# Two graph-network layers with attention, expert, convolution and key-retrieval blocks on 1250 nodes

A Trainium2 kernel in Tile, and a series of changes to it. Each change is traced through the code, then its result is given.

The kernel keeps the 1250 nodes, padded to 1280, as ten tiles of 128 partitions and works through its blocks with tile pools that are opened and closed in turn. Edges are handled in groups of eight columns of 128: equal keys are summed by matmuls, reduced on VectorE into `tot` and added to the DRAM table `adj` by indirect transfers, with manual dependencies between consecutive groups. TensorE writes its products to PSUM tiles, among them those of the tags "mm", "acc" and "tr", and VectorE or ScalarE copies them out. In the block `l1`, `adjT` holds source nodes in its rows and target nodes in its columns; its column sums give the degree factors, and `X` receives the pooled-attention product, the normalised aggregate and the bias. Dependencies between accesses, and slot reuse within a tag, order the engines.

## The inputs

The reference program's inputs, by name, type and shape:

~~~text
x: float32 [1250, 512]
src: int32 [40000]
dst: int32 [40000]
edge_attr_8: float32 [40000, 8]
L0_gnn_Wq: float32 [512, 512]
L0_gnn_bq: float32 [512]
L0_gnn_Wk: float32 [512, 512]
L0_gnn_bk: float32 [512]
L0_gnn_Wv: float32 [512, 512]
L0_gnn_bv: float32 [512]
L0_gnn_Wo: float32 [512, 512]
L0_gnn_bo: float32 [512]
L0_gnn_ln_att_g: float32 [512]
L0_gnn_ln_att_b: float32 [512]
L0_gnn_ln_ff_g: float32 [512]
L0_gnn_ln_ff_b: float32 [512]
L0_gnn_W1: float32 [1024, 512]
L0_gnn_b1: float32 [1024]
L0_gnn_W2: float32 [512, 1024]
L0_gnn_b2: float32 [512]
L0_mix_Wq: float32 [512, 8, 64]
L0_mix_bq: float32 [8, 64]
L0_mix_Wk: float32 [512, 8, 64]
L0_mix_bk: float32 [8, 64]
L0_mix_Wv: float32 [512, 8, 64]
L0_mix_bv: float32 [8, 64]
L0_mix_Wo: float32 [8, 64, 512]
L0_mix_bo: float32 [512]
L0_mix_ln1_scale: float32 [512]
L0_mix_ln1_bias: float32 [512]
L0_mix_W1: float32 [512, 256]
L0_mix_b1: float32 [256]
L0_mix_W2: float32 [256, 512]
L0_mix_b2: float32 [512]
L0_mix_ln2_scale: float32 [512]
L0_mix_ln2_bias: float32 [512]
L0_ffn_ln_g: float32 [512]
L0_ffn_ln_b: float32 [512]
L0_ffn_Wq: float32 [512, 512]
L0_ffn_Wk: float32 [512, 512]
L0_ffn_Wv: float32 [512, 512]
L0_ffn_Wo: float32 [512, 512]
L0_ffn_qn_g: float32 [64]
L0_ffn_kn_g: float32 [64]
L0_ffn_gate_W: float32 [512, 8]
L0_ffn_gate_b: float32 [8]
L0_ffn_W1: float32 [8, 512, 256]
L0_ffn_b1: float32 [8, 256]
L0_ffn_W2: float32 [8, 256, 512]
L0_ffn_b2: float32 [8, 512]
L1_gnn_W_gcn: float32 [512, 512]
L1_gnn_b_gcn: float32 [512]
L1_gnn_W_dense: float32 [512, 512]
L1_gnn_b_dense: float32 [512]
L1_mix_w_qkv: float32 [1536, 512]
L1_mix_w_proj: float32 [512, 512]
L1_mix_b_proj: float32 [512]
L1_mix_w_q: float32 [8, 64]
L1_mix_w_k: float32 [8, 64]
L1_ffn_w_q: float32 [512, 512]
L1_ffn_keys: float32 [8, 256, 2, 32]
L1_ffn_weight_down_embed: float32 [8192, 512]
L1_ffn_weight_up_embed: float32 [8192, 512]
~~~

## The kernel

This version passes the check below. Parts that the changes do not touch are left out, as marked.

~~~python
import math
from contextlib import ExitStack
import numpy as np
import concourse.bass as bass
import concourse.tile as tile
from concourse import mybir
from concourse.masks import make_identity
from concourse._compat import with_exitstack
F32 = mybir.dt.float32
BF16 = mybir.dt.bfloat16
I32 = mybir.dt.int32
U32 = mybir.dt.uint32
AF = mybir.ActivationFunctionType
OP = mybir.AluOpType
AX = mybir.AxisListType
PSUM = bass.MemoryType.PSUM
DRAM = bass.MemoryType.DRAM
SYNC = mybir.DependencyInfo(mybir.DependencyClass.Sync, mybir.DependencyReason.DATA)
P = 128
N = 1250
NP = 1280
NT = NP // P
TAIL = N - (NT - 1) * P
C = 512
KC = C // P
H = 8
D = C // H
E = 40000
EF = E // P
EC = EF + 1
EREM = E - EF * P
G = 8
CH = H + 1
NKEY = NP * NP
NG = -(-EC // G)
NROW = NKEY + (G + 1) * P
BIG = 1.0e30
LOWEST = -3.0e38
WSHIFT = 40.0
CHUNKS = ((0, 512), (512, 512), (1024, 256))
GROUPS = ((0, 4), (4, 4), (8, 2))
NEXP = 8
TOPK = 16
NKEYS = 256
COLS = {}
# ... lines 46 to 51 left out
NCOL = sum(n for _, n in COLS.values())
MIX_ROWS = ("mix_bk", "mix_bv", "mix_bo", "ln1_s", "ln1_b", "mix_b2", "ln2_s", "ln2_b")
GNN_ROWS = ("gnn_bv", "gnn_bo", "gnn_b2")
L1_ROWS = ("dense_b", "proj_b")
@with_exitstack
def tile_gps_layers(ctx: ExitStack, tc: tile.TileContext, a, out):
    nc = tc.nc
    const = ctx.enter_context(tc.tile_pool(name="const", bufs=1))
    s_psum = ctx.enter_context(ExitStack())
    psum = s_psum.enter_context(tc.tile_pool(name="psum", bufs=1, space=PSUM))
    dram = ctx.enter_context(tc.tile_pool(name="dram", bufs=1, space=DRAM))
    def ps_mm(shape=(P, 512), name="mm"):
        return psum.tile(list(shape), F32, tag="mm", bufs=4, name=name)
    def ps_acc(shape=(P, 512), name="acc"):
        return psum.tile(list(shape), F32, tag="acc", bufs=2, name=name)
    def ps_tr(shape=(P, 512), name="tr"):
        return psum.tile(list(shape), F32, tag="tr", bufs=2, name=name)
    ident = const.tile([P, P], F32, name="ident")
    make_identity(nc, ident)
    ones = const.tile([P, P], F32, name="ones")
    nc.vector.memset(ones, 1.0)
    diff = const.tile([P, P], F32, name="diff")
    nc.gpsimd.iota(diff, pattern=[[1, P]], base=0, channel_multiplier=-1,
                   allow_small_or_imprecise_dtypes=True)
    tri_t = const.tile([P, P], F32, name="tri_t")
    nc.vector.tensor_scalar(tri_t, diff, 0.0, None, op0=OP.is_ge)
    identb = const.tile([P, P], BF16, name="identb")
    nc.vector.tensor_copy(identb, ident)
    onesb = const.tile([P, P], BF16, name="onesb")
    nc.vector.memset(onesb, 1.0)
    cspread = const.tile([P, 2, P], F32, name="cspread")
    nc.vector.memset(cspread, 0.0)
    for i in range(2):
        for e in range(2):
            r = 64 * i + 32 * e
            nc.vector.memset(cspread[r:r + 1, i, e * D:(e + 1) * D], 1.0)
    cmask = const.tile([P, P], F32, name="cmask")
    nc.vector.tensor_scalar(cmask, diff, 0.0, -BIG, op0=OP.is_gt, op1=OP.mult)
    cols = const.tile([P, NCOL], F32, name="cols")
    nc.scalar.dma_start(cols, a["cols"])
    def col(name, j=0, n=1, p0=0, p1=P):
        c0 = COLS[name][0] + j
        return cols[p0:p1, c0:c0 + n]
    def rows_bc(pool, src, n, width=C, name="rows", eng=nc.sync):
        t = pool.tile([P, n, width], F32, name=name)
        eng.dma_start(t.rearrange("p r c -> p (r c)"),
                          bass.AP(tensor=src.tensor, offset=src.offset, ap=[[0, P], [1, n * width]]))
        return t
    def load_w(pool, name, kc, n, tag="w", bufs=None, eng=nc.sync):
        t = pool.tile([P, kc, n], F32, tag=tag, name=name, bufs=bufs)
        eng.dma_start(t, a[name].rearrange("(c p) o -> p c o", p=P))
        return t
    def rsqrt(pool, v, shape, eps, name, tag="rs"):
        w = pool.tile(shape, F32, tag=tag + "w", name=name + "w")
        nc.vector.tensor_scalar_add(w, v, eps)
        s = pool.tile(shape, F32, tag=tag + "s", name=name + "s")
        nc.scalar.activation(s, w, AF.Sqrt)
        r = pool.tile(shape, F32, tag=tag + "r", name=name + "r")
        nc.vector.reciprocal(r, s)
        nc.vector.tensor_mul(s, r, r)
        nc.vector.tensor_mul(s, s, w)
        nc.vector.tensor_scalar(s, s, -0.5, 1.5, op0=OP.mult, op1=OP.add)
        nc.vector.tensor_mul(r, r, s)
        return r
    def norm_stats(pool, x_t, eps, name):
        st = pool.tile([P, 6], F32, tag="ln_st", name=name + "st")
        nc.vector.bn_stats(st, x_t)
        mv = pool.tile([P, 2], F32, tag="ln_mv", name=name + "mv")
        nc.vector.bn_aggr(mv, st)
        return mv[:, 0:1], rsqrt(pool, mv[:, 1:2], [P, 1], eps, name)
    def norm(pool, dst, x_t, eps, name):
        m, r = norm_stats(pool, x_t, eps, name)
        nc.vector.tensor_scalar(dst, x_t, m, r, op0=OP.subtract, op1=OP.mult)
    def norm_affine(pool, dst, x_t, eps, g, b, name):
        m, r = norm_stats(pool, x_t, eps, name)
        nc.vector.scalar_tensor_tensor(dst, x_t, m, g, op0=OP.subtract, op1=OP.mult)
        nc.vector.scalar_tensor_tensor(dst, dst, r, b, op0=OP.mult, op1=OP.add)
    def transposed(dst, tiles, t, gain=None, shift=None):
        ps = ps_tr((P, KC, P))
        for c in range(KC):
            nc.tensor.transpose(ps[:, c, :], tiles[:, c * P:(c + 1) * P], ident)
        to = dst[:, :, t * P:(t + 1) * P]
        if gain is None:
            nc.any.tensor_copy(to, ps)
        else:
            for c in range(KC):
                nc.vector.tensor_scalar(to[:, c, :], ps[:, c, :], col(gain, c), col(shift, c),
                                        op0=OP.mult, op1=OP.add)
    def mm(ps, pairs):
        for i, (l, r) in enumerate(pairs):
            nc.tensor.matmul(ps, lhsT=l, rhs=r, start=i == 0, stop=i == len(pairs) - 1)
    def node_mm(ps, xT, t, w, n0=0, n1=C):
        mm(ps, [(xT[:, c, t * P:(t + 1) * P], w[:, c, n0:n1]) for c in range(xT.shape[1])])
    def chan_mm(ps, w, m, xT, c0, cn):
        mm(ps, [(w[:, c, m * P:(m + 1) * P], xT[:, c, c0:c0 + cn]) for c in range(xT.shape[1])])
    adj = dram.tile([NROW, CH], F32, name="adj")
    key_d = dram.tile([EC, P], F32, name="key_d")
    cnt_d = dram.tile([NP, NP], F32, name="cnt_d")
    q_d = dram.tile([P, KC, NP], F32, name="q_d")
    xm_d = dram.tile([NP, C], F32, name="xm_d")
    xb_d = dram.tile([NP, C], F32, name="xb_d")
    x1_d = dram.tile([NP, C], F32, name="x1_d")
    s_xn = ctx.enter_context(ExitStack())
    pxn = s_xn.enter_context(tc.tile_pool(name="xn", bufs=1, side="right"))
    xn = pxn.tile([P, NT, C], F32, tag="xn", name="xn")
    s_edge = ctx.enter_context(ExitStack())
    pe = s_edge.enter_context(tc.tile_pool(name="edge", bufs=1, side="right"))
    s_tmp = ctx.enter_context(ExitStack())
    ptmp = s_tmp.enter_context(tc.tile_pool(name="edgetmp", bufs=1, side="right"))
    zrow = ptmp.tile([P, 1800], F32, name="zrow")
# ... lines 162 to 168 left out
    def edge_column(name, src, width, dt, fill):
        t = ptmp.tile([P, EC, width] if width > 1 else [P, EC], dt, name=name)
        nc.vector.memset(t[:, EF], fill) if width > 1 else nc.vector.memset(t[:, EF:EC], fill)
        nc.scalar.dma_start(t[:, :EF], src[0:EF * P].rearrange(
            "(p j) k -> p j k" if width > 1 else "(p j) -> p j", j=EF))
        tail = src[EF * P:E]
        nc.scalar.dma_start(t[:EREM, EF] if width > 1 else t[:EREM, EF:EC],
                          tail if width > 1 else tail[:, None])
        return t
# ... lines 178 to 180 left out
    spare_i = pe.tile([P, G + 1], I32, name="spare_i")
    nc.gpsimd.iota(spare_i, pattern=[[P, G + 1]], base=NKEY, channel_multiplier=1)
    spare = pe.tile([P, G + 1], F32, name="spare")
    nc.vector.tensor_copy(spare, spare_i)
    key = pe.tile([P, EC], F32, name="key")
    srcf = pe.tile([P, EC], F32, name="srcf")
# ... lines 187 to 195 left out
    for c0 in range(0, EC, P):
# ... lines 197 to 199 left out
        kt = ptmp.tile([P, P], F32, tag="kt", name="kt", bufs=2)
        nc.vector.tensor_copy(kt[:cn], ps[:cn, :])
        nc.scalar.dma_start(key_d[c0:c0 + cn, :], kt[:cn])
    mx = pe.tile([P, H], F32, name="mx")
# ... lines 204 to 206 left out
    mxt = pe.tile([H, 1], F32, name="mxt")
# ... lines 208 to 215 left out
    w3 = pe.tile([P, EC, W3], BF16, name="w3")
# ... lines 217 to 223 left out
    upto = pe.tile([P, G, P], BF16, name="upto")
# ... lines 225 to 227 left out
    pew = s_edge.enter_context(tc.tile_pool(name="edgew", bufs=2, side="right"))
    scattered = []
    def scatter_edges():
        for c0 in range(0, EC, G):
            g = min(G, EC - c0)
            kr = pew.tile([P, G * P], F32, name="kr")
            queue = nc.scalar if c0 < 2 * G else nc.sync
            queue.dma_start(kr[:, :g * P],
                            bass.AP(tensor=key_d.tensor, offset=key_d.offset + c0 * P, ap=[[0, P], [1, g * P]]))
            cnt = pew.tile([P, G], F32, name="before")
            acc = ps_acc((P, G, W3), name="pairs")
            for c in range(g):
                n = (c + 1) * P
                eq = pew.tile([P, G * P], BF16, name="eq", bufs=3)
                nc.vector.scalar_tensor_tensor(
                    eq[:, :n], kr[:, :n], key[:, c0 + c:c0 + c + 1],
                    upto[:, G - 1 - c:, :].rearrange("p c x -> p (c x)"), op0=OP.is_equal, op1=OP.mult,
                    accum_out=cnt[:, c:c + 1])
                for k in range(c + 1):
                    nc.tensor.matmul(acc[:, k, :], lhsT=eq[:, k * P:(k + 1) * P], rhs=w3[:, c0 + c, :],
                                     start=c == 0, stop=c == g - 1, skip_group_check=True)
            tot = pew.tile([P, G, CH], F32, name="tot", bufs=NG)
            nc.vector.tensor_reduce(tot[:, :g], acc[:, :g].rearrange("p c (t n) -> p c n t", t=3),
                                    axis=AX.X, op=OP.add)
            row = pew.tile([P, G], F32, name="row")
            nc.vector.scalar_tensor_tensor(row[:, :g], cnt[:, :g], 1.0, keyrel[:, c0:c0 + g],
                                           op0=OP.is_equal, op1=OP.mult)
            idx = pew.tile([P, G], I32, name="idx", bufs=NG)
            nc.vector.tensor_tensor(idx[:, :g], row[:, :g], spare[:, :g], op=OP.add)
            prev, cur = (scattered[-1] if scattered else []), []
            for c in range(g):
                st = nc.gpsimd.indirect_dma_start(
                    out=adj, out_offset=bass.IndirectOffsetOnAxis(ap=idx[:, c:c + 1], axis=0),
                    in_=tot[:, c, :], in_offset=None, compute_op=OP.add)
                for x in cur:
                    tc.declare_no_dep(st.ins, x.ins, reason="rows of a group differ")
                for x in prev:
                    tc.add_manual_dep(st.ins, x.ins.name, SYNC, reason="rows of groups may agree")
# ... lines 266 to 269 left out
    def pump(n):
        for _ in range(n):
            next(edges, None)
    with tc.tile_pool(name="mix", bufs=1) as pm, tc.tile_pool(name="mixw", bufs=2) as pw:
        nc.vector.memset(xn[:, NT - 1, :], 0.0)
        for t in range(NT):
            n = TAIL if t == NT - 1 else P
            nc.scalar.dma_start(xn[:n, t, :], a["x"][t * P:t * P + n, :])
        wk = load_w(pm, "L0_mix_Wk", KC, C, bufs=2, eng=nc.scalar)
        wv = load_w(pm, "L0_mix_Wv", KC, C, bufs=2, eng=nc.scalar)
        rows = rows_bc(pm, a["mix_rows"], len(MIX_ROWS), name="mixrows", eng=nc.scalar)
        def row(name):
            return rows[:, MIX_ROWS.index(name), :]
        xnT = pm.tile([P, KC, NP], F32, tag="a", name="xnT")
        def load_x(t):
            x_t = pw.tile([P, C], F32, tag="x_t", name="x_t")
            if t == NT - 1:
                nc.vector.memset(x_t, 0.0)
                nc.sync.dma_start(x_t[:TAIL], a["x"][t * P:N, :])
            else:
                nc.sync.dma_start(x_t, a["x"][t * P:(t + 1) * P, :])
            return x_t
# ... lines 292 to 296 left out
        bqe = pm.tile([P, KC], F32, name="bqe")
# ... lines 298 to 300 left out
        kp = pm.tile([P, NT, C], F32, tag="b", name="kp")
        va = pm.tile([P, NT, H, D + 1], F32, tag="c", name="va")
# ... lines 303 to 314 left out
        qpT = pm.tile([P, KC, NP], F32, tag="d", name="qpT")
# ... lines 316 to 322 left out
        kv = pm.tile([P, KC, 2, D + 1], F32, name="kv")
# ... lines 324 to 337 left out
        h = pm.tile([P, NT, C], F32, tag="b", name="h")
        hT = pm.tile([P, KC, NP], F32, tag="a", name="hT")
        for t in range(NT):
            tc0 = slice(t * P, (t + 1) * P)
            at = pw.tile([P, H, D], F32, tag="at", name="at")
            rden = pw.tile([P, H], F32, tag="rden", name="rden")
# ... lines 344 to 351 left out
            aT = pw.tile([P, KC, P], F32, tag="aT", name="aT")
# ... lines 353 to 361 left out
        hid = pm.tile([P, 2, NP], F32, tag="c", name="hid")
# ... lines 363 to 368 left out
        for t in range(NT):
# ... lines 370 to 372 left out
            f = pw.tile([P, C], F32, tag="f", name="f")
# ... lines 374 to 379 left out
    def shift_row(pool, qt, mx):
        for i in range(2):
            ps = ps_tr((P, 4, P), name="shift")
            for j in range(4):
                nc.tensor.matmul(ps[D:D + 1, j, :], lhsT=mx[:, 4 * i + j:4 * i + j + 1], rhs=ident,
                                 start=True, stop=True)
            nc.scalar.activation(qt[D:D + 1, 4 * i:4 * i + 4, :], ps[D:D + 1], AF.Copy, scale=-1.0)
    def weighted_values(pool, qt, kT, va, groups, weigh, name):
        att = pool.tile([P, H, D], F32, tag="att", name=name)
        n_tiles = sum(n for _, n in groups)
        for i in range(2):
            acc = ps_acc((P, 4, D + 1), name="av")
            for j in range(4):
                hd = 4 * i + j
                done = 0
                for gi, (d0, dn) in enumerate(groups):
# ... lines 396 to 399 left out
                    e = pool.tile([P, 4, P], F32, tag="e", name="e", bufs=3)
# ... lines 401 to 406 left out
            den = pool.tile([P, 4], F32, tag="den", name="den")
            nc.vector.tensor_copy(den, acc[:, :, D])
            nc.vector.scalar_tensor_tensor(den, den, 0.0, den, op0=OP.is_equal, op1=OP.add)
            rden = pool.tile([P, 4], F32, tag="rden", name="rden")
# ... lines 411 to 414 left out
    def half(e):
        return slice(e * D, (e + 1) * D)
    s_gkv = ctx.enter_context(ExitStack())
    pg = s_gkv.enter_context(tc.tile_pool(name="gkv", bufs=1))
    kT = pg.tile([P, KC, NP], F32, name="kT")
    va = pg.tile([P, NT, C], F32, name="gva")
    with tc.tile_pool(name="gqkv", bufs=2) as pq:
# ... lines 422 to 425 left out
        zT = pq.tile([P, KC, NP], F32, name="zT", bufs=1)
        for t in range(NT):
            z = pq.tile([P, C], F32, tag="z", name="z")
            norm(pq, z, xn[:, t, :], 1e-5, "lnz")
            transposed(zT, z, t, "att_g", "att_b")
            xb = pq.tile([P, C], F32, tag="xb", name="xb")
            nc.vector.tensor_tensor(xb, xn[:, t, :], gbv[:, 1, :], op=OP.add)
            nc.scalar.dma_start(xb_d[t * P:(t + 1) * P, :], xb)
        for c0, cn in CHUNKS:
            for m in range(KC):
# ... lines 436 to 440 left out
                qs = pq.tile([P, 512], F32, tag="qs", name="qs", bufs=3)
# ... lines 442 to 453 left out
    SW = 256
    adj_v = adj[0:NKEY, :].rearrange("(d s) c -> d (s c)", s=NP)
    with (tc.tile_pool(name="gatt", bufs=1) as pa, tc.tile_pool(name="gattw", bufs=2) as pw,
          tc.tile_pool(name="gpsum", bufs=1, space=PSUM) as psum):
        def ps_pair(name):
            return psum.tile([P, 2, 512], F32, tag="pair", bufs=2, name=name)
        def ps_one(shape=(P, 512), dt=F32, name="one"):
            return psum.tile(list(shape), dt, tag="one", bufs=1, name=name)
        wo = load_w(pa, "gnn_WoT", KC, C)
        svs = [pa.tile([P, KC, 2, D], BF16, name=f"gsv{i}") for i in range(2)]
        for sv in svs:
            nc.gpsimd.memset(sv, 0.0)
        pick = pa.tile([P, 2, 32], F32, name="pick")
# ... lines 467 to 469 left out
        pid = pa.tile([P, 1], F32, name="pid")
        nc.gpsimd.iota(pid, pattern=[[0, 1]], base=0, channel_multiplier=1,
                       allow_small_or_imprecise_dtypes=True)
        spread = pa.tile([P, KC, P], F32, name="gspread")
# ... lines 474 to 478 left out
        def load_slabs(s0):
            slabs = []
            for d in range(NT):
                sl = pw.tile([P, SW, CH], F32, tag="slab", name="slab", bufs=11)
                ld = nc.sync.dma_start(sl.rearrange("p s c -> p (s c)"),
                                       adj_v[d * P:(d + 1) * P, s0 * CH:(s0 + SW) * CH])
                for x in scattered[-1]:
                    tc.add_manual_dep(ld.ins, x.ins.name, SYNC, reason="all edges are in")
                slabs.append(sl)
            return slabs
        def find_max(s0, slabs):
            q = pw.tile([P, KC, SW], F32, tag="q", name="q")
            nc.scalar.dma_start(q, q_d[:, :, s0:s0 + SW])
            sh = pw.tile([P, KC, SW], BF16, tag="sh", name="sh")
            for i in range(SW // P):
                t = s0 // P + i
                mine = slice(i * P, (i + 1) * P)
                cnt = pa.tile([P, NP], F32, name="cnt")
                none = pw.tile([P, NP], BF16, tag="none", name="none")
                mxc = pw.tile([P, H, len(CHUNKS)], F32, tag="mxc", name="mxc")
                for g, (d0, dn) in enumerate(GROUPS):
# ... lines 500 to 505 left out
                    for m in range(KC):
# ... lines 507 to 510 left out
                        for e in range(2):
                            junk = pw.tile([P, 512], BF16, tag="junk", name="junk")
# ... lines 513 to 517 left out
                mx = pw.tile([P, H], F32, tag="mx", name="mx")
# ... lines 519 to 530 left out
        def attend(s0, slabs, q, sh):
            avs = [psum.tile([P, 2, SW], F32, tag="av", bufs=2, name="av") for _ in range(2)]
            dn = psum.tile([P, SW], F32, tag="dn", bufs=1, name="dn")
            for d in range(0, NT, 2):
                for g in range(2):
                    exs = []
                    for i in range(2):
# ... lines 538 to 549 left out
                        ex = pw.tile([P, 2, SW, 2], F32, tag="ex", name="ex", bufs=3)
# ... lines 551 to 571 left out
            rd = pw.tile([P, SW], F32, tag="rd", name="rd")
# ... lines 573 to 575 left out
            attT = pa.tile([P, KC, SW], F32, name="attT")
            for m in range(KC):
                bc = ps_one(name="bc")
                nc.tensor.matmul(bc[:, :SW], lhsT=spread[:, m, :], rhs=rd, start=True, stop=True)
                bs = pw.tile([P, SW], F32, tag="bs", name="bs")
                nc.scalar.copy(bs, bc[:, :SW])
                nc.vector.tensor_tensor(attT[:, m, :], avs[m // 2][:, m % 2, :], bs, op=OP.mult)
            for i in range(SW // P):
                t = s0 // P + i
                x1 = pw.tile([P, C], F32, tag="x1", name="x1")
# ... lines 586 to 601 left out
    psum = s_psum.enter_context(tc.tile_pool(name="psum2", bufs=1, space=PSUM))
    pxn = ctx.enter_context(tc.tile_pool(name="xn2", bufs=1))
    X = ctx.enter_context(tc.tile_pool(name="X", bufs=1)).tile([P, NT, C], F32, name="X")
    with tc.tile_pool(name="gff", bufs=1) as pf, tc.tile_pool(name="gffw", bufs=2) as pw:
        w1 = load_w(pf, "gnn_W1T", KC, 1024, tag="w1")
        w2 = load_w(pf, "gnn_W2T", 8, C, tag="w2")
        zT = pf.tile([P, KC, NP], F32, name="zT2")
        for t in range(NT):
            nc.sync.dma_start(X[:, t, :], x1_d[t * P:(t + 1) * P, :])
            z = pw.tile([P, C], F32, tag="z", name="z")
            norm(pw, z, X[:, t, :], 1e-5, "lnf")
            transposed(zT, z, t, "ff_g", "ff_b")
        for c0, cn in CHUNKS:
            hT = pw.tile([P, 8, 512], F32, tag="hT", name="hT")
# ... lines 616 to 619 left out
            for t in range(c0 // P, (c0 + cn) // P):
                xm = pw.tile([P, C], F32, tag="xm", name="xm", bufs=3)
# ... lines 622 to 626 left out
    with tc.tile_pool(name="fy", bufs=1) as py:
        yT = py.tile([P, KC, NP], F32, name="yT")
        s_psum.close()
        with (tc.tile_pool(name="fatt", bufs=1) as pf, tc.tile_pool(name="fattw", bufs=2) as pw,
              tc.tile_pool(name="fpsum", bufs=1, space=PSUM) as psum):
            def ps_pair(name):
                return psum.tile([P, 2, 512], F32, tag="pair", bufs=2, name=name)
# ... lines 634 to 636 left out
            gains = pf.tile([P, 2], F32, name="gains")
# ... lines 638 to 641 left out
            hxT = pxn.tile([P, KC, NP], F32, tag="xn", name="hxT")
            qT = pf.tile([P, KC, NP], F32, name="fqT")
            kT = pf.tile([P, KC, NP], F32, name="fkT")
            va = pf.tile([P, NT, C], F32, name="fva")
            sh = pf.tile([P, KC, NP], BF16, name="fsh")
            svs = [pf.tile([P, KC, 2, D], BF16, name=f"fsv{i}") for i in range(2)]
            for sv in svs:
                nc.gpsimd.memset(sv, 0.0)
            def unit_heads(dst, t, w, gain, name):
                ps = psum.tile([P, C], F32, tag="mm", bufs=1, name="mm")
                node_mm(ps, hxT, t, w)
                sq = pw.tile([P, C], F32, tag="sq", name="sq")
                nc.scalar.activation(sq, ps, AF.Square)
                ss = pw.tile([P, H], F32, tag="ss", name="ss")
                nc.vector.tensor_reduce(ss, sq.rearrange("p (h d) -> p h d", h=H), axis=AX.X, op=OP.add)
                r = rsqrt(pw, ss, [P, H], 1e-12, name, tag="l2")
                u = pw.tile([P, H, D], F32, tag="u", name="u")
# ... lines 659 to 666 left out
            for t in range(NT):
                z = pw.tile([P, C], F32, tag="z", name="z")
# ... lines 669 to 682 left out
            def half(e):
                return slice(e * D, (e + 1) * D)
            def find_max(t):
                groups = [(k0, min(512, (t + 1) * P - k0)) for k0 in range(0, (t + 1) * P, 512)]
                ng = len(groups) + 1
                mxc = pw.tile([P, H, ng], F32, tag=f"mxc{ng}", name="mxc")
                for m in range(KC):
                    for i, (k0, kn) in enumerate(groups):
# ... lines 691 to 699 left out
                        if last:
                            for e in range(2):
                                junk = pw.tile([P, P], BF16, tag="junk", name="junk")
# ... lines 703 to 706 left out
                mx = pw.tile([P, H], F32, tag="mx", name="mx")
# ... lines 708 to 713 left out
                pt = psum.tile([P, KC, P], BF16, tag="mm", bufs=1, name="shT")
# ... lines 715 to 717 left out
            def attend(c0, cn):
                attT = pw.tile([P, KC, 512], F32, tag="attT", name="attT", bufs=1)
                jn = (c0 + cn) // P
                for g in range(2):
                    av = [psum.tile([P, 512], F32, tag="av", bufs=2, name="av") for _ in range(2)]
                    dn = psum.tile([P, 512], F32, tag="dn", bufs=1, name="dn")
                    for j in range(jn):
# ... lines 725 to 727 left out
                        for i in range(2):
# ... lines 729 to 736 left out
                            ex = pw.tile([P, 2, 512], F32, tag="ex", name="ex", bufs=4)
                            nc.scalar.activation(ex[:, :, :n], st[:, :, :n], AF.Exp, scale=0.125)
                            if s0 == j * P:
                                nc.vector.scalar_tensor_tensor(
                                    ex[:, :, :P], ex[:, :, :P], 2.0,
                                    tri_t[:, None, :].to_broadcast([P, 2, P]), op0=OP.min, op1=OP.mult)
                            es.append(ex)
                        to = slice(s0 - c0, cn)
                        for i in range(2):
                            for e in range(2):
# ... lines 747 to 749 left out
                        for i in range(2):
                            for e in range(2):
                                r = 64 * i + 32 * e
                                nc.tensor.matmul(dn[r:r + 32, to], lhsT=ones[:, :32], rhs=es[i][:, e, :n],
                                                 start=j == 0, stop=j == jn - 1)
                    rd = pw.tile([P, 512], F32, tag="rd", name="rd")
                    nc.vector.reciprocal(rd[:, :cn], dn[:, :cn])
                    for i in range(2):
                        bc = psum.tile([P, 512], F32, tag="mm", bufs=1, name="bc")
                        nc.tensor.matmul(bc[:, :cn], lhsT=cspread[:, i, :], rhs=rd[:, :cn],
                                         start=True, stop=True)
                        bs = pw.tile([P, 512], F32, tag="bs", name="bs")
                        nc.scalar.copy(bs[:, :cn], bc[:, :cn])
                        nc.vector.tensor_tensor(attT[:, 2 * g + i, :cn], av[i][:, :cn], bs[:, :cn], op=OP.mult)
                for m in range(KC):
                    ps = ps_pair("y")
# ... lines 766 to 771 left out
        psum = s_psum.enter_context(tc.tile_pool(name="psum2", bufs=1, space=PSUM))
        with tc.tile_pool(name="moe", bufs=1) as pf, tc.tile_pool(name="moew", bufs=2) as pw:
            gw = load_w(pf, "L0_ffn_gate_W", KC, NEXP, tag="gw")
            gb = rows_bc(pf, a["L0_ffn_gate_b"], 1, NEXP, name="gb")
            eb2 = pf.tile([NEXP, C], F32, name="eb2")
            nc.sync.dma_start(eb2, a["L0_ffn_b2"])
            gate = pf.tile([P, NT, NEXP], F32, name="gate")
            for t in range(NT):
                ps = ps_tr((P, NEXP))
                node_mm(ps, yT, t, gw, 0, NEXP)
                nc.vector.tensor_tensor(gate[:, t, :], ps, gb[:, 0, :], op=OP.add)
            gr = pf.tile([P, NT], F32, name="gr")
            nc.vector.tensor_reduce(gr, gate, axis=AX.X, op=OP.max)
            nc.vector.tensor_tensor(gate, gate, gr[:, :, None].to_broadcast([P, NT, NEXP]), op=OP.subtract)
            nc.scalar.activation(gate, gate, AF.Exp)
            nc.vector.tensor_reduce(gr, gate, axis=AX.X, op=OP.add)
            nc.vector.reciprocal(gr, gr)
            nc.vector.tensor_tensor(gate, gate, gr[:, :, None].to_broadcast([P, NT, NEXP]), op=OP.mult)
            for t in range(NT):
                ps = ps_tr((P, P))
                nc.tensor.transpose(ps[:NEXP, :], gate[:, t, :], ident)
                gT = pw.tile([NEXP, P], F32, tag="gT", name="gT")
# ... lines 794 to 797 left out
            for e in range(NEXP):
                w1 = pw.tile([P, KC, 256], F32, tag="w1", name="w1", bufs=3)
                nc.sync.dma_start(w1, a["L0_ffn_W1"][e].rearrange("(c p) o -> p c o", p=P))
                w2 = pw.tile([P, 2, C], F32, tag="w2", name="w2", bufs=3)
                nc.sync.dma_start(w2, a["L0_ffn_W2"][e].rearrange("(c p) o -> p c o", p=P))
                for c0, cn in CHUNKS:
                    hT = pw.tile([P, 2, 512], F32, tag="hT", name="hT", bufs=3)
                    for m in range(2):
                        ps = ps_mm()
                        chan_mm(ps[:, :cn], w1, m, yT, c0, cn)
                        nc.scalar.activation(hT[:, m, :cn], ps[:, :cn], AF.Gelu_apprx_tanh,
                                             bias=col("moe_b1", 2 * e + m))
                    for t in range(c0 // P, (c0 + cn) // P):
                        ps = ps_mm()
                        node_mm(ps, hT, t - c0 // P, w2)
                        nc.vector.scalar_tensor_tensor(X[:, t, :], ps, gate[:, t, e:e + 1], X[:, t, :],
                                                       op0=OP.mult, op1=OP.add)
    with tc.tile_pool(name="l1", bufs=1) as pl, tc.tile_pool(name="l1w", bufs=2) as pw:
        brow = rows_bc(pl, a["l1_rows"], len(L1_ROWS), name="l1rows")
        adjT = pl.tile([P, NT, NP], F32, name="adjT")
        for t in range(NT):
            nc.scalar.dma_start(adjT[:, t, :], cnt_d[t * P:(t + 1) * P, :])
        wg = load_w(pl, "gcn_WgT", KC, C, bufs=3)
        wd = load_w(pl, "L1_gnn_W_dense", KC, C, bufs=3)
        xs = pxn.tile([P, NT, C], F32, tag="xn", name="xs")
        xT = pl.tile([P, KC, NP], F32, name="l1xT")
        for t in range(NT):
            norm(pw, xs[:, t, :], X[:, t, :], 1e-5, "ln1")
            transposed(xT, xs[:, t, :], t)
        wgd = pl.tile([P, KC, C], F32, name="wgd")
        for m in range(KC):
            ps = ps_mm()
            mm(ps, [(wg[:, c, m * P:(m + 1) * P], wd[:, c, :]) for c in range(KC)])
            nc.any.tensor_copy(wgd[:, m, :], ps)
        ps = ps_mm()
        mm(ps, [(col("gcn_b", c).to_broadcast([P, P]), wd[:, c, :]) for c in range(KC)])
        bsum = pl.tile([P, C], F32, name="bsum")
        nc.vector.tensor_tensor(bsum, ps, brow[:, 0, :], op=OP.add)
        nc.vector.tensor_tensor(bsum, bsum, brow[:, 1, :], op=OP.add)
        wqn = load_w(pl, "l1_Wq", KC, C, bufs=3)
        wqt = load_w(pl, "l1_WqT", KC, C, tag="wqt")
        wkn = load_w(pl, "l1_Wk", KC, C, bufs=3)
        wkt = load_w(pl, "l1_WkT", KC, C, bufs=3)
        def by_head(v, name):
            bd = pw.tile([P, KC, H], F32, tag="bd", name=name)
            nc.vector.memset(bd, 0.0)
            for j in range(KC):
                for e in range(2):
                    p = slice(e * D, (e + 1) * D)
                    nc.vector.tensor_copy(bd[p, j, 2 * j + e:2 * j + e + 1], v[p, j:j + 1])
            return bd
        def pooled(v, wn, wt, name):
            bd = by_head(v, name + "bd")
            ps = ps_tr((P, KC, H))
            for m in range(KC):
                mm(ps[:, m, :], [(wn[:, c, m * P:(m + 1) * P], bd[:, c, :]) for c in range(KC)])
            wf = pw.tile([P, KC, H], F32, tag="wf", name="wf")
            nc.any.tensor_copy(wf, ps)
            lg = pl.tile([H, NP], F32, tag="lg", name="lg")
            for c0, cn in CHUNKS:
                ps = ps_mm()
                mm(ps[:H, :cn], [(wf[:, c, :], xT[:, c, c0:c0 + cn]) for c in range(KC)])
                nc.scalar.activation(lg[:, c0:c0 + cn], ps[:H, :cn], AF.Copy, scale=D ** -0.5)
            m_ = pw.tile([H, 1], F32, tag="sm", name="sm")
            nc.vector.tensor_reduce(m_, lg[:, :N], axis=AX.X, op=OP.max, negate=True)
            s_ = pw.tile([H, 1], F32, tag="ssum", name="ssum")
# ... lines 864 to 866 left out
            al = pw.tile([P, NT, H], F32, tag="al", name="al")
            ps = ps_tr((P, NT, H))
            for t in range(NT):
                nc.tensor.transpose(ps[:, t, :], lg[:, t * P:(t + 1) * P], ident[:H, :H])
            nc.any.tensor_copy(al, ps)
            ps = ps_tr((P, KC, H))
            for c in range(KC):
                for t in range(NT):
                    n = TAIL if t == NT - 1 else P
                    nc.tensor.matmul(ps[:, c, :], lhsT=xs[:n, t, c * P:(c + 1) * P], rhs=al[:n, t, :],
                                     start=t == 0, stop=t == NT - 1)
            xa = pw.tile([P, KC, H], F32, tag="xa", name="xa")
            nc.any.tensor_copy(xa, ps)
            ps = ps_tr((P, KC, H))
            for m in range(KC):
                mm(ps[:, m, :], [(wt[:, c, m * P:(m + 1) * P], xa[:, c, :]) for c in range(KC)])
            g = pl.tile([P, KC], F32, name=name)
            for j in range(KC):
                for e in range(2):
                    p = slice(e * D, (e + 1) * D)
                    nc.vector.tensor_copy(g[p, j:j + 1], ps[p, j, 2 * j + e:2 * j + e + 1])
            return g
        gq = pooled(col("l1_wq", 0, 4), wqn, wqt, "gq")
        nc.vector.tensor_mul(gq, gq, col("l1_wk", 0, 4))
        gk = pooled(gq, wkn, wkt, "gk")
        wvn = load_w(pl, "l1_Wv", KC, C, bufs=3)
        wpt = load_w(pl, "l1_WpT", KC, C, bufs=3)
        for c in range(KC):
            nc.vector.tensor_scalar_mul(wpt[:, c, :], wpt[:, c, :], gk[:, c:c + 1])
        wf = wqt
        for m in range(KC):
            ps = ps_mm()
            mm(ps, [(wvn[:, c, m * P:(m + 1) * P], wpt[:, c, :]) for c in range(KC)])
            nc.vector.tensor_tensor(wf[:, m, :], ps, wqt[:, m, :], op=OP.add)
        for t in range(NT):
            nc.vector.tensor_tensor(adjT[:, t, t * P:(t + 1) * P], adjT[:, t, t * P:(t + 1) * P], ident,
                                    op=OP.add)
        dinv = pl.tile([P, NP], F32, name="dinv")
        cn = NP // 5
        for c0 in range(0, NP, cn):
            ps = ps_mm()
            mm(ps[:, :cn], [(ones, adjT[:, t, c0:c0 + cn]) for t in range(NT)])
            r = rsqrt(pw, ps[:, :cn], [P, cn], 0.0, "deg", tag="deg")
            nc.any.tensor_copy(dinv[:, c0:c0 + cn], r)
        dcol = pl.tile([P, NT], F32, name="dcol")
        ps = ps_tr((P, NT))
        for t in range(NT):
            nc.tensor.transpose(ps[:, t:t + 1], dinv[0:1, t * P:(t + 1) * P], ident[0:1, 0:1])
        nc.any.tensor_copy(dcol, ps)
        for t in range(NT):
            nc.vector.tensor_scalar_mul(xs[:, t, :], xs[:, t, :], dcol[:, t:t + 1])
        agT = pl.tile([P, KC, NP], F32, name="agT")
        for c0, cn in CHUNKS:
            for m in range(KC):
                ps = ps_mm()
                mm(ps[:, :cn], [(xs[:, t, m * P:(m + 1) * P], adjT[:, t, c0:c0 + cn]) for t in range(NT)])
                nc.vector.tensor_tensor(agT[:, m, c0:c0 + cn], ps[:, :cn], dinv[:, c0:c0 + cn], op=OP.mult)
        for t in range(NT):
            tc0 = slice(t * P, (t + 1) * P)
            ps = ps_mm()
            mm(ps, [(xT[:, c, tc0], wf[:, c, :]) for c in range(KC)]
               + [(agT[:, c, tc0], wgd[:, c, :]) for c in range(KC)])
            nc.vector.tensor_tensor(X[:, t, :], X[:, t, :], ps, op=OP.add)
            nc.vector.tensor_tensor(X[:, t, :], X[:, t, :], bsum, op=OP.add)
    with tc.tile_pool(name="peer", bufs=1) as pl, tc.tile_pool(name="peerw", bufs=2) as pw:
        wq = load_w(pl, "L1_ffn_w_q", KC, C, tag="wq")
        keys = load_w(pl, "peer_keys", 2, NKEYS, tag="keys")
        down = load_w(pl, "peer_down", KC, NKEYS, tag="down")
        up = load_w(pl, "peer_up", 2, C, tag="up")
        qscale = float(1.0 / np.sqrt(1.0 + 1e-5))
        for t in range(NT):
            z = pw.tile([P, C], F32, tag="z", name="z")
            norm(pw, z, X[:, t, :], 1e-5, "lnp")
            xT = pw.tile([P, KC, P], F32, tag="xT", name="xT")
            transposed(xT, z, 0)
            ps = ps_mm((P, KC, P))
            for m in range(KC):
                chan_mm(ps[:, m, :], wq, m, xT, 0, P)
            qT = pw.tile([P, KC, P], F32, tag="qT", name="qT")
            nc.scalar.activation(qT, ps, AF.Copy, scale=qscale)
            v = pw.tile([P, H, TOPK], F32, tag="v", name="v")
            ix = pw.tile([P, H, TOPK], U32, tag="ix", name="ix")
            for hd in range(H):
                p = slice((hd % 4) * 32, (hd % 4 + 1) * 32)
                ps = ps_mm((P, NKEYS), name="sim")
                nc.tensor.matmul(ps, lhsT=qT[p, hd // 4, :], rhs=keys[p, hd // 4, :], start=True, stop=True)
                sim = pw.tile([P, NKEYS], F32, tag="sim", name="sim", bufs=3)
                nc.scalar.copy(sim, ps)
                rest = pw.tile([P, NKEYS], F32, tag="rest", name="rest", bufs=3)
                nc.vector.max(v[:, hd, 0:8], sim)
# ... lines 957 to 960 left out
            ixf = pw.tile([P, H, TOPK], F32, tag="ixf", name="ixf")
            nc.vector.tensor_copy(ixf, ix)
            sc = pw.tile([P, H, TOPK, TOPK], F32, tag="sc", name="sc")
            nc.vector.tensor_tensor(sc, v[:, :, :, None].to_broadcast([P, H, TOPK, TOPK]),
                                    ixf[:, :, None, :].to_broadcast([P, H, TOPK, TOPK]), op=OP.add)
            wsum = pw.tile([P, NKEYS], F32, tag="wsum", name="wsum")
            for hd in range(H):
                s = sc[:, hd].rearrange("p a b -> p (a b)")
                top = pw.tile([P, 2, 8], F32, tag="top", name="top")
                r1 = pw.tile([P, NKEYS], F32, tag="rest", name="r1", bufs=3)
# ... lines 971 to 974 left out
                nm = pw.tile([P, 1], F32, tag="nm", name="nm")
                nc.vector.tensor_scalar_mul(nm, top[:, 0, 0:1], -1.0)
                ex = pw.tile([P, NKEYS], F32, tag="ex", name="ex")
                nc.scalar.activation(ex, s, AF.Exp, bias=nm)
                den = pw.tile([P, 1], F32, tag="den", name="den")
# ... lines 980 to 988 left out
            ge = pw.tile([P, NKEYS], F32, tag="ge", name="ge")
# ... lines 990 to 994 left out
            gT = pw.tile([P, 2, P], F32, tag="gT", name="gT")
# ... lines 996 to 998 left out
            o = pw.tile([P, C], F32, tag="o", name="o")
# ... lines 1000 to 1003 left out
    def t(x):
        return np.ascontiguousarray(np.asarray(x).T)
    def chan(x):
        return t(np.asarray(x).reshape(-1, P))
    def half(x):
        y = np.zeros((P, 1), np.float32)
        y[:D, 0] = x
        return y
# ... lines 1012 to 1049 left out
def kernel(**inputs):
    import concourse.bacc as bacc
    from concourse.bass_utils import run_bass_kernel_spmd
    nc = bacc.Bacc("TRN2", target_bir_lowering=False, num_devices=1)
    arrays = laid_out(inputs)
    a = {k[3:]: nc.dram_tensor(k, v.shape, mybir.dt.from_np(v.dtype), kind="ExternalInput").ap()
         for k, v in arrays.items()}
    out = nc.dram_tensor("out", (N, C), F32, kind="ExternalOutput").ap()
    with tile.TileContext(nc) as tc:
        tile_gps_layers(tc, a, out)
    r = run_bass_kernel_spmd(nc, [arrays], core_ids=[0])
    return np.asarray(r.results[0]["out"])
~~~

## The check

Each version is built for the chip and then run in the instruction-level simulator with its race detector on. The run must end, and the outputs must be finite and agree with the reference within bounds. A version can fail by a data race (a PSUM bank conflict among them), a semaphore race, a deadlock, NaN or inf, wrong values, a read of memory that it has not written, or a refusal by the build. The simulator fills memory that was never written with NaN and refuses most reads of bytes that still belong to an earlier tile. Tile gives a tile its slot at its first write; tiles of one tag take their slots in the order in which the code first writes them, while other ready work may be reordered; a deadlock over slots is found when the kernel is built.

## Change 1, to the kernel above

~~~diff
--- before.py
+++ after.py
@@ -920,7 +920,23 @@
             for m in range(KC):
                 ps = ps_mm()
                 mm(ps[:, :cn], [(xs[:, t, m * P:(m + 1) * P], adjT[:, t, c0:c0 + cn]) for t in range(NT)])
-                nc.vector.tensor_tensor(agT[:, m, c0:c0 + cn], ps[:, :cn], dinv[:, c0:c0 + cn], op=OP.mult)
+                nc.any.tensor_copy(agT[:, m, c0:c0 + cn], ps[:, :cn])
+        wgd = pl.tile([P, KC, C], F32, name="wgd")
+        for m in range(KC):
+            ps = ps_mm()
+            mm(ps, [(wg[:, c, m * P:(m + 1) * P], wd[:, c, :]) for c in range(KC)])
+            nc.any.tensor_copy(wgd[:, m, :], ps)
+        ps = ps_mm()
+        mm(ps, [(col("gcn_b", c).to_broadcast([P, P]), wd[:, c, :]) for c in range(KC)])
+        bsum = pl.tile([P, C], F32, name="bsum")
+        nc.vector.tensor_tensor(bsum, ps, brow[:, 0, :], op=OP.add)
+        nc.vector.tensor_tensor(bsum, bsum, brow[:, 1, :], op=OP.add)
+        for t in range(NT):
+            tc0 = slice(t * P, (t + 1) * P)
+            nc.vector.tensor_tensor(X[:, t, :], X[:, t, :], bsum, op=OP.add)
+            ps = ps_mm()
+            mm(ps, [(agT[:, c, tc0], wgd[:, c, :]) for c in range(KC)])
+            nc.vector.scalar_tensor_tensor(X[:, t, :], ps, dcol[:, t:t + 1], X[:, t, :], op0=OP.mult, op1=OP.add)
         for t in range(NT):
             tc0 = slice(t * P, (t + 1) * P)
             ps = ps_mm()
~~~

The change copies `agT` out of PSUM without the `dinv` factor, computes `wgd` and `bsum` a second time after it, and adds a loop that accumulates the `dcol`-scaled product and `bsum` into `X`. Two things are to be checked: whether `wg` and `wd` can keep their "w" slots until the second `wgd` without a circular wait, and whether `X` receives the aggregate term and `bsum` exactly once.

Pool `l1` gives tag "w" three slots, and seven loads use it in code order: `wg`, `wd`, `wqn`, `wkn`, `wkt`, `wvn`, `wpt`; `wqt` has a tag of its own. The added matmuls read `wg` and `wd` after `agT`, so two slots stay taken. In the third, `wqn`, `wkn` and `wkt` can follow one another, since `pooled` reads `wn` and `wt` in separate matmuls, `wn` first. Then `wvn` takes it, and `wpt` finds none of the three free.

`wvn` is freed by the `wf` matmuls, which also read `wpt`. `wg` and `wd` are freed by the added `wgd` and `bsum` matmuls. These write `ps_mm()` tiles of tag "mm", which are first written in code order, behind the four `wf` tiles, and those wait for `wpt`. The circle closes at the load of `wpt`.

The update of `X` is wrong too: the added loop gives it the scaled product and `bsum`, and the unchanged last loop adds `agT` times `wgd` and `bsum` again. The deadlock is met first, while the kernel is built.

Verdict: it deadlocks.

Result: the version deadlocked.

~~~text
DeadlockException: Deadlock detected!
Tile l1_WpT_13538 (needed by I-13539, InstDMACopy from kernel.py::102) is waiting for a slot of tag 'w' of pool 'l1' (bufs=3); all of that tag's slots are held by L1_gnn_W_dense_13008, gcn_WgT_13006, l1_Wv_13536.
If the tiles on a line above must be live at the same time, raise bufs= for their tag or give some of them another tag.
  line 1074, in kernel: with tile.TileContext(nc) as tc:
~~~

## Change 2, to the kernel above

~~~diff
--- before.py
+++ after.py
@@ -246,7 +246,7 @@
                 for k in range(c + 1):
                     nc.tensor.matmul(acc[:, k, :], lhsT=eq[:, k * P:(k + 1) * P], rhs=w3[:, c0 + c, :],
                                      start=c == 0, stop=c == g - 1, skip_group_check=True)
-            tot = pew.tile([P, G, CH], F32, name="tot", bufs=NG)
+            tot = pew.tile([P, G, CH], F32, name="tot", bufs=4)
             nc.vector.tensor_reduce(tot[:, :g], acc[:, :g].rearrange("p c (t n) -> p c n t", t=3),
                                     axis=AX.X, op=OP.add)
             row = pew.tile([P, G], F32, name="row")
~~~

The change lowers the buffer count of `tot` in `scatter_edges` from `NG` to 4, so that groups of edges reuse its slots. Two things are to be checked: whether a `tot` slot is rewritten only after all `indirect_dma_start` transfers of its earlier group have read it, and whether those transfers can finish without depending on any work that waits for that slot.

`EC` is 313 and `G` is 8, so there are 40 groups, and `tot` has one call site. Each `tot` is written by `nc.vector.tensor_reduce` and read by up to eight transfers through `in_=tot[:, c, :]`. A slot is released only after all accessors of its tile. `tc.declare_no_dep(st.ins, x.ins, ...)` removes edges between transfers of one group, not the edge from a transfer to the release. The reduction of group k + 4 therefore waits for every transfer of group k. The Trainium skill's DMA page states that the full semaphore count means all data has landed, so the source has been read by then.

A transfer of group k needs its own `tot`, its own `idx`, whose 40 slots are never reused, and through `tc.add_manual_dep` the transfers in `prev`. All of these stand earlier in the code. The new slot wait of group k + 4 also points back, to group k. A waiting reduction keeps one of two "acc" slots, which delays only work that stands later in the code. Every wait points to earlier code, so no circle forms, and the summed rows are unchanged.

Verdict: it passes the check.

Result: the version passed the check.

## Change 3, to the kernel above

~~~diff
--- before.py
+++ after.py
@@ -79,12 +79,12 @@
     nc.vector.tensor_copy(identb, ident)
     onesb = const.tile([P, P], BF16, name="onesb")
     nc.vector.memset(onesb, 1.0)
-    cspread = const.tile([P, 2, P], F32, name="cspread")
-    nc.vector.memset(cspread, 0.0)
+    spread = const.tile([P, 2, P], F32, name="spread")
+    nc.vector.memset(spread, 0.0)
     for i in range(2):
         for e in range(2):
             r = 64 * i + 32 * e
-            nc.vector.memset(cspread[r:r + 1, i, e * D:(e + 1) * D], 1.0)
+            nc.vector.memset(spread[r:r + 1, i, e * D:(e + 1) * D], 1.0)
     cmask = const.tile([P, P], F32, name="cmask")
     nc.vector.tensor_scalar(cmask, diff, 0.0, -BIG, op0=OP.is_gt, op1=OP.mult)
     cols = const.tile([P, NCOL], F32, name="cols")
@@ -756,7 +756,7 @@
                     nc.vector.reciprocal(rd[:, :cn], dn[:, :cn])
                     for i in range(2):
                         bc = psum.tile([P, 512], F32, tag="mm", bufs=1, name="bc")
-                        nc.tensor.matmul(bc[:, :cn], lhsT=cspread[:, i, :], rhs=rd[:, :cn],
+                        nc.tensor.matmul(bc[:, :cn], lhsT=spread[:, i, :], rhs=rd[:, :cn],
                                          start=True, stop=True)
                         bs = pw.tile([P, 512], F32, tag="bs", name="bs")
                         nc.scalar.copy(bs[:, :cn], bc[:, :cn])
~~~

The change renames the constant tile `cspread` to `spread`, at its creation and in the `bc` matmul of the `fatt` block. Two things are to be checked: whether `attend` in the `gatt` block reads the `gspread` tile through the name `spread`, and whether `spread` names the constant tile when `attend` in the `fatt` block runs.

`spread` is one local name of `tile_gps_layers`, and a `with` block opens no scope. In `gatt`, `spread = pa.tile([P, KC, P], F32, name="gspread")` rebinds it before `attend` runs, so `lhsT=spread[:, m, :]` reads `gspread` there, as intended.

No later line binds the name back. In `fatt`, `lhsT=spread[:, i, :]` also reads `gspread`, a tile of the closed pool `gatt`, made for another layout. Its release now waits for that reader. Pool `gff`, opened on the same side after `gatt` closes, lacks that space, so `zT` cannot be written. Behind it the tiles pile up: two "tr" slots hold `t` = 0 and 1, two `z` slots 2 and 3, two "ln_mv" slots 4 and 5, two "ln_st" slots 6 and 7. The three `xm` slots stay loaded, since `hT` needs `zT`.

The reader stands behind this block: `fpsum` takes all eight banks (2 × 2 + 1 + 2 + 1), and `psum2` had six of them (4 + 2). The attention of `fatt` waits for `gff`, which waits for `gspread`: the circle is closed at build, before any wrong constant could count.

Verdict: it deadlocks.

Result: the version deadlocked.

~~~text
DeadlockException: Deadlock detected!
Tile xm_9195 (needed by I-9196, InstDMACopy from kernel.py::622) is waiting for a slot of tag 'xm' (without tag= or offset=, a tile's tag is its name) of pool 'gffw' (bufs=3); all of that tag's slots are held by xm_9156, xm_9169, xm_9182.
Tile tr_8916 (needed by I-8917, InstMatmult from kernel.py::132) is waiting for a slot of tag 'tr' (without tag= or offset=, a tile's tag is its name) of pool 'psum2' (bufs=2); all of that tag's slots are held by tr_8864, tr_8890.
Tile lnfmv_9007 (needed by I-9008, InstBNStatsAggregate from kernel.py::120) is waiting for a slot of tag 'ln_mv' of pool 'gffw' (bufs=2); all of that tag's slots are held by lnfmv_8955, lnfmv_8981.
[cut]
~~~

## Change 4, to the kernel above

~~~diff
--- before.py
+++ after.py
@@ -824,16 +824,17 @@
         for t in range(NT):
             norm(pw, xs[:, t, :], X[:, t, :], 1e-5, "ln1")
             transposed(xT, xs[:, t, :], t)
-        wgd = pl.tile([P, KC, C], F32, name="wgd")
-        for m in range(KC):
-            ps = ps_mm()
-            mm(ps, [(wg[:, c, m * P:(m + 1) * P], wd[:, c, :]) for c in range(KC)])
-            nc.any.tensor_copy(wgd[:, m, :], ps)
-        ps = ps_mm()
-        mm(ps, [(col("gcn_b", c).to_broadcast([P, P]), wd[:, c, :]) for c in range(KC)])
-        bsum = pl.tile([P, C], F32, name="bsum")
-        nc.vector.tensor_tensor(bsum, ps, brow[:, 0, :], op=OP.add)
-        nc.vector.tensor_tensor(bsum, bsum, brow[:, 1, :], op=OP.add)
+        for t in range(NT):
+            nc.vector.tensor_tensor(adjT[:, t, t * P:(t + 1) * P], adjT[:, t, t * P:(t + 1) * P], ident,
+                                    op=OP.add)
+        ps = ps_tr((P, NT))
+        for d in range(NT):
+            mm(ps[:, d:d + 1], [(adjT[:, t, d * P:(d + 1) * P], ones[:, 0:1]) for t in range(NT)])
+        deg = pl.tile([P, NT], F32, name="deg")
+        nc.vector.tensor_copy(deg, ps)
+        dcol = rsqrt(pl, deg, [P, NT], 0.0, "dcol", tag="deg")
+        for t in range(NT):
+            nc.vector.tensor_scalar_mul(adjT[:, t, :], adjT[:, t, :], dcol[:, t:t + 1])
         wqn = load_w(pl, "l1_Wq", KC, C, bufs=3)
         wqt = load_w(pl, "l1_WqT", KC, C, tag="wqt")
         wkn = load_w(pl, "l1_Wk", KC, C, bufs=3)
@@ -855,7 +856,7 @@
             nc.any.tensor_copy(wf, ps)
             lg = pl.tile([H, NP], F32, tag="lg", name="lg")
             for c0, cn in CHUNKS:
-                ps = ps_mm()
+                ps = ps_acc()
                 mm(ps[:H, :cn], [(wf[:, c, :], xT[:, c, c0:c0 + cn]) for c in range(KC)])
                 nc.scalar.activation(lg[:, c0:c0 + cn], ps[:H, :cn], AF.Copy, scale=D ** -0.5)
             m_ = pw.tile([H, 1], F32, tag="sm", name="sm")
@@ -869,12 +870,15 @@
             for t in range(NT):
                 nc.tensor.transpose(ps[:, t, :], lg[:, t * P:(t + 1) * P], ident[:H, :H])
             nc.any.tensor_copy(al, ps)
+            ps = ps_acc()
+            for t in range(NT):
+                n = TAIL if t == NT - 1 else P
+                nc.tensor.matmul(ps[:H], lhsT=al[:n, t, :], rhs=xs[:n, t, :], start=t == 0, stop=t == NT - 1)
+            xh = pw.tile([H, C], F32, tag="xh", name="xh")
+            nc.scalar.copy(xh, ps[:H])
             ps = ps_tr((P, KC, H))
             for c in range(KC):
-                for t in range(NT):
-                    n = TAIL if t == NT - 1 else P
-                    nc.tensor.matmul(ps[:, c, :], lhsT=xs[:n, t, c * P:(c + 1) * P], rhs=al[:n, t, :],
-                                     start=t == 0, stop=t == NT - 1)
+                nc.tensor.transpose(ps[:, c, :], xh[:, c * P:(c + 1) * P], ident[:H, :H])
             xa = pw.tile([P, KC, H], F32, tag="xa", name="xa")
             nc.any.tensor_copy(xa, ps)
             ps = ps_tr((P, KC, H))
@@ -898,36 +902,33 @@
             ps = ps_mm()
             mm(ps, [(wvn[:, c, m * P:(m + 1) * P], wpt[:, c, :]) for c in range(KC)])
             nc.vector.tensor_tensor(wf[:, m, :], ps, wqt[:, m, :], op=OP.add)
-        for t in range(NT):
-            nc.vector.tensor_tensor(adjT[:, t, t * P:(t + 1) * P], adjT[:, t, t * P:(t + 1) * P], ident,
-                                    op=OP.add)
-        dinv = pl.tile([P, NP], F32, name="dinv")
-        cn = NP // 5
-        for c0 in range(0, NP, cn):
-            ps = ps_mm()
-            mm(ps[:, :cn], [(ones, adjT[:, t, c0:c0 + cn]) for t in range(NT)])
-            r = rsqrt(pw, ps[:, :cn], [P, cn], 0.0, "deg", tag="deg")
-            nc.any.tensor_copy(dinv[:, c0:c0 + cn], r)
-        dcol = pl.tile([P, NT], F32, name="dcol")
-        ps = ps_tr((P, NT))
-        for t in range(NT):
-            nc.tensor.transpose(ps[:, t:t + 1], dinv[0:1, t * P:(t + 1) * P], ident[0:1, 0:1])
-        nc.any.tensor_copy(dcol, ps)
-        for t in range(NT):
-            nc.vector.tensor_scalar_mul(xs[:, t, :], xs[:, t, :], dcol[:, t:t + 1])
         agT = pl.tile([P, KC, NP], F32, name="agT")
         for c0, cn in CHUNKS:
             for m in range(KC):
                 ps = ps_mm()
                 mm(ps[:, :cn], [(xs[:, t, m * P:(m + 1) * P], adjT[:, t, c0:c0 + cn]) for t in range(NT)])
-                nc.vector.tensor_tensor(agT[:, m, c0:c0 + cn], ps[:, :cn], dinv[:, c0:c0 + cn], op=OP.mult)
+                nc.any.tensor_copy(agT[:, m, c0:c0 + cn], ps[:, :cn])
+        wgd = pl.tile([P, KC, C], F32, name="wgd")
+        for m in range(KC):
+            ps = ps_mm()
+            mm(ps, [(wg[:, c, m * P:(m + 1) * P], wd[:, c, :]) for c in range(KC)])
+            nc.any.tensor_copy(wgd[:, m, :], ps)
+        ps = ps_mm()
+        mm(ps, [(col("gcn_b", c).to_broadcast([P, P]), wd[:, c, :]) for c in range(KC)])
+        bsum = pl.tile([P, C], F32, name="bsum")
+        nc.vector.tensor_tensor(bsum, ps, brow[:, 0, :], op=OP.add)
+        nc.vector.tensor_tensor(bsum, bsum, brow[:, 1, :], op=OP.add)
+        for t in range(NT):
+            tc0 = slice(t * P, (t + 1) * P)
+            nc.vector.tensor_tensor(X[:, t, :], X[:, t, :], bsum, op=OP.add)
+            ps = ps_mm()
+            mm(ps, [(agT[:, c, tc0], wgd[:, c, :]) for c in range(KC)])
+            nc.vector.scalar_tensor_tensor(X[:, t, :], ps, dcol[:, t:t + 1], X[:, t, :], op0=OP.mult, op1=OP.add)
         for t in range(NT):
             tc0 = slice(t * P, (t + 1) * P)
             ps = ps_mm()
-            mm(ps, [(xT[:, c, tc0], wf[:, c, :]) for c in range(KC)]
-               + [(agT[:, c, tc0], wgd[:, c, :]) for c in range(KC)])
+            mm(ps, [(xT[:, c, tc0], wf[:, c, :]) for c in range(KC)])
             nc.vector.tensor_tensor(X[:, t, :], X[:, t, :], ps, op=OP.add)
-            nc.vector.tensor_tensor(X[:, t, :], X[:, t, :], bsum, op=OP.add)
     with tc.tile_pool(name="peer", bufs=1) as pl, tc.tile_pool(name="peerw", bufs=2) as pw:
         wq = load_w(pl, "L1_ffn_w_q", KC, C, tag="wq")
         keys = load_w(pl, "peer_keys", 2, NKEYS, tag="keys")
~~~

The change normalises `adjT` early through `dcol`, moves `wgd` and `bsum` after `agT`, routes `pooled` through `ps_acc` and `xh`, and splits the final update of `X`. Two things are to be checked: whether both degree factors and the self loop enter the aggregate exactly once, and whether the "w" loads up to `wpt` can all get slots while `wg` and `wd` are held for the later `wgd`.

`ident` is added to `adjT` once, `deg` holds the column sums, and `dcol` scales the source rows of `adjT`. `xs` stays unscaled and `agT` is a plain copy. The target factor comes from `dcol[:, t:t + 1]` in the `scalar_tensor_tensor` into `X`. The last loop keeps only `xT` times `wf`, and `bsum` is added once. The arithmetic holds.

Tag "w" of pool `l1` has three slots for `wg`, `wd`, `wqn`, `wkn`, `wkt`, `wvn` and `wpt`, in that order. The only readers of `wg` and `wd` now stand after `agT`, so two slots stay taken. `wqn`, `wkn` and `wkt` pass through the third in turn, because `pooled` reads `wn` and `wt` in separate matmuls. `wvn` then takes it, and `wpt` has no slot.

`wvn` leaves only after the `wf` matmuls, which read `wpt` as well. `wg` and `wd` leave only after the `wgd` and `bsum` matmuls, whose "mm" tiles are first written after the four "mm" tiles of `wf` and the twelve of `agT`. The `wf` tiles wait for `wpt`, so the load of `wpt` waits on itself: a deadlock.

Verdict: it deadlocks.

Result: the version deadlocked.

~~~text
DeadlockException: Deadlock detected!
Tile l1_WpT_13592 (needed by I-13593, InstDMACopy from kernel.py::102) is waiting for a slot of tag 'w' of pool 'l1' (bufs=3); all of that tag's slots are held by L1_gnn_W_dense_13008, gcn_WgT_13006, l1_Wv_13590.
If the tiles on a line above must be live at the same time, raise bufs= for their tag or give some of them another tag.
  line 1059, in kernel: with tile.TileContext(nc) as tc:
~~~

## Change 5, to the kernel above

~~~diff
--- before.py
+++ after.py
@@ -834,6 +834,17 @@
         bsum = pl.tile([P, C], F32, name="bsum")
         nc.vector.tensor_tensor(bsum, ps, brow[:, 0, :], op=OP.add)
         nc.vector.tensor_tensor(bsum, bsum, brow[:, 1, :], op=OP.add)
+        for t in range(NT):
+            nc.vector.tensor_tensor(adjT[:, t, t * P:(t + 1) * P], adjT[:, t, t * P:(t + 1) * P], ident,
+                                    op=OP.add)
+        ps = ps_tr((P, NT))
+        for d in range(NT):
+            mm(ps[:, d:d + 1], [(adjT[:, t, d * P:(d + 1) * P], ones[:, 0:1]) for t in range(NT)])
+        deg = pl.tile([P, NT], F32, name="deg")
+        nc.vector.tensor_copy(deg, ps)
+        dcol = rsqrt(pl, deg, [P, NT], 0.0, "dcol", tag="deg")
+        for t in range(NT):
+            nc.vector.tensor_scalar_mul(adjT[:, t, :], adjT[:, t, :], dcol[:, t:t + 1])
         wqn = load_w(pl, "l1_Wq", KC, C, bufs=3)
         wqt = load_w(pl, "l1_WqT", KC, C, tag="wqt")
         wkn = load_w(pl, "l1_Wk", KC, C, bufs=3)
@@ -869,12 +880,15 @@
             for t in range(NT):
                 nc.tensor.transpose(ps[:, t, :], lg[:, t * P:(t + 1) * P], ident[:H, :H])
             nc.any.tensor_copy(al, ps)
+            ps = ps_acc()
+            for t in range(NT):
+                n = TAIL if t == NT - 1 else P
+                nc.tensor.matmul(ps[:H], lhsT=al[:n, t, :], rhs=xs[:n, t, :], start=t == 0, stop=t == NT - 1)
+            xh = pw.tile([H, C], F32, tag="xh", name="xh")
+            nc.scalar.copy(xh, ps[:H])
             ps = ps_tr((P, KC, H))
             for c in range(KC):
-                for t in range(NT):
-                    n = TAIL if t == NT - 1 else P
-                    nc.tensor.matmul(ps[:, c, :], lhsT=xs[:n, t, c * P:(c + 1) * P], rhs=al[:n, t, :],
-                                     start=t == 0, stop=t == NT - 1)
+                nc.tensor.transpose(ps[:, c, :], xh[:, c * P:(c + 1) * P], ident[:H, :H])
             xa = pw.tile([P, KC, H], F32, tag="xa", name="xa")
             nc.any.tensor_copy(xa, ps)
             ps = ps_tr((P, KC, H))
@@ -898,36 +912,23 @@
             ps = ps_mm()
             mm(ps, [(wvn[:, c, m * P:(m + 1) * P], wpt[:, c, :]) for c in range(KC)])
             nc.vector.tensor_tensor(wf[:, m, :], ps, wqt[:, m, :], op=OP.add)
-        for t in range(NT):
-            nc.vector.tensor_tensor(adjT[:, t, t * P:(t + 1) * P], adjT[:, t, t * P:(t + 1) * P], ident,
-                                    op=OP.add)
-        dinv = pl.tile([P, NP], F32, name="dinv")
-        cn = NP // 5
-        for c0 in range(0, NP, cn):
-            ps = ps_mm()
-            mm(ps[:, :cn], [(ones, adjT[:, t, c0:c0 + cn]) for t in range(NT)])
-            r = rsqrt(pw, ps[:, :cn], [P, cn], 0.0, "deg", tag="deg")
-            nc.any.tensor_copy(dinv[:, c0:c0 + cn], r)
-        dcol = pl.tile([P, NT], F32, name="dcol")
-        ps = ps_tr((P, NT))
-        for t in range(NT):
-            nc.tensor.transpose(ps[:, t:t + 1], dinv[0:1, t * P:(t + 1) * P], ident[0:1, 0:1])
-        nc.any.tensor_copy(dcol, ps)
-        for t in range(NT):
-            nc.vector.tensor_scalar_mul(xs[:, t, :], xs[:, t, :], dcol[:, t:t + 1])
         agT = pl.tile([P, KC, NP], F32, name="agT")
         for c0, cn in CHUNKS:
             for m in range(KC):
                 ps = ps_mm()
                 mm(ps[:, :cn], [(xs[:, t, m * P:(m + 1) * P], adjT[:, t, c0:c0 + cn]) for t in range(NT)])
-                nc.vector.tensor_tensor(agT[:, m, c0:c0 + cn], ps[:, :cn], dinv[:, c0:c0 + cn], op=OP.mult)
+                nc.any.tensor_copy(agT[:, m, c0:c0 + cn], ps[:, :cn])
+        for t in range(NT):
+            tc0 = slice(t * P, (t + 1) * P)
+            nc.vector.tensor_tensor(X[:, t, :], X[:, t, :], bsum, op=OP.add)
+            ps = ps_mm()
+            mm(ps, [(agT[:, c, tc0], wgd[:, c, :]) for c in range(KC)])
+            nc.vector.scalar_tensor_tensor(X[:, t, :], ps, dcol[:, t:t + 1], X[:, t, :], op0=OP.mult, op1=OP.add)
         for t in range(NT):
             tc0 = slice(t * P, (t + 1) * P)
             ps = ps_mm()
-            mm(ps, [(xT[:, c, tc0], wf[:, c, :]) for c in range(KC)]
-               + [(agT[:, c, tc0], wgd[:, c, :]) for c in range(KC)])
+            mm(ps, [(xT[:, c, tc0], wf[:, c, :]) for c in range(KC)])
             nc.vector.tensor_tensor(X[:, t, :], X[:, t, :], ps, op=OP.add)
-            nc.vector.tensor_tensor(X[:, t, :], X[:, t, :], bsum, op=OP.add)
     with tc.tile_pool(name="peer", bufs=1) as pl, tc.tile_pool(name="peerw", bufs=2) as pw:
         wq = load_w(pl, "L1_ffn_w_q", KC, C, tag="wq")
         keys = load_w(pl, "peer_keys", 2, NKEYS, tag="keys")
~~~

The change normalises `adjT` early through `dcol`, drops `dinv`, computes the pooled sum as `xh` followed by transposes, and splits the final update of `X` into two loops. Two things are to be checked: whether the self loop and both degree factors enter the aggregate exactly once, and whether the transposes of `xh` give `xa` the same layout and values as the matmuls they replace.

`adjT` has source nodes in its rows and targets in its columns. The block adds `ident` once, and `ps[:, d:d + 1]` sums column `d * P + p` into partition p, so `dcol` lies one node per partition. `tensor_scalar_mul` puts the source factor on the rows after the sums are read. The later `ident` loop, `dinv` and the scaling of `xs` are gone, and `agT` is copied plainly. `dcol[:, t:t + 1]` then scales the product with `wgd`, whose rows are target nodes. `bsum` is added in the first loop only, and the second adds `xT` times `wf`.

The old matmuls gave `ps[:, c, :]` as `xs` transposed times `al`, summed over ten tiles. The new ones give `al` transposed times `xs`, eight partitions by 512 columns, exactly one bank, over the same rows with `n` = 98 in the last tile. `xh` is copied out, and each transpose turns an 8 by 128 slice into 128 by 8 at the same `c`. No transpose accumulates, so sharing a bank is harmless. `wg` and `wd` are still read by the early `wgd` and `bsum`, so their slots come free for the later loads.

Verdict: it passes the check.

Result: the version passed the check.

## Change 6, to the kernel above

~~~diff
--- before.py
+++ after.py
@@ -920,7 +920,13 @@
             for m in range(KC):
                 ps = ps_mm()
                 mm(ps[:, :cn], [(xs[:, t, m * P:(m + 1) * P], adjT[:, t, c0:c0 + cn]) for t in range(NT)])
-                nc.vector.tensor_tensor(agT[:, m, c0:c0 + cn], ps[:, :cn], dinv[:, c0:c0 + cn], op=OP.mult)
+                nc.any.tensor_copy(agT[:, m, c0:c0 + cn], ps[:, :cn])
+        for t in range(NT):
+            tc0 = slice(t * P, (t + 1) * P)
+            nc.vector.tensor_tensor(X[:, t, :], X[:, t, :], bsum, op=OP.add)
+            ps = ps_mm()
+            mm(ps, [(agT[:, c, tc0], wgd[:, c, :]) for c in range(KC)])
+            nc.vector.scalar_tensor_tensor(X[:, t, :], ps, dcol[:, t:t + 1], X[:, t, :], op0=OP.mult, op1=OP.add)
         for t in range(NT):
             tc0 = slice(t * P, (t + 1) * P)
             ps = ps_mm()
~~~

The change copies `agT` out of PSUM without the `dinv` factor and inserts a loop before the final one that adds `bsum` and the `dcol`-scaled product of `agT` and `wgd` to `X`. Two things are to be checked: whether `dcol[:, t:t + 1]` supplies the target-node factor that `dinv` supplied, and whether `X` receives the aggregate term and `bsum` exactly once over both loops.

`dcol` is built by transposing `dinv[0:1, t * P:(t + 1) * P]` into column `t`, so `dcol[p, t]` is the factor of node `t * P + p`. `X[:, t, :]` and the product of `agT[:, c, tc0]` with `wgd` have those nodes on their partitions. Scaling after this product equals scaling the columns of `agT` before it, and `xs` already carries the source factor. The inserted loop thus adds a correctly normalised aggregate, plus `bsum`.

The last loop is unchanged. For each of the ten tiles its matmul list still ends with `[(agT[:, c, tc0], wgd[:, c, :]) for c in range(KC)]`, and its last line still adds `bsum`. `agT` no longer holds `dinv`, so this second aggregate lacks the target factor.

For a node of degree 4 the factor should be 1/2. The first loop contributes 1/2 and the second 1, so the aggregate enters with 3/2, three times its right size, and the excess grows with the degree. `bsum` enters twice. No slot wait stops the run: each `ps_mm()` tile is read and released in turn, so it ends with a wrong `X`.

Verdict: it gives wrong values.

Result: the version gave wrong values.

~~~text
output 0 (1250, 512): relative error 1.462e+00 (under 2e-2 is asked for); farthest at (0, 200): -14657.1640625 for -403.326416015625
~~~
